# A change to a kernel

A Trainium2 kernel in raw Bass. Each change is traced through the code before it is run; then its result is given, and at the end why.

## The inputs

The reference program's inputs, by name, type and shape:

~~~text
L0_attn_a_x: float32 [16, 512, 256]
L0_attn_a_Wq: float32 [256, 256]
L0_attn_a_bq: float32 [256]
L0_attn_a_Wk: float32 [256, 256]
L0_attn_a_bk: float32 [256]
L0_attn_a_Wv: float32 [256, 256]
L0_attn_a_bv: float32 [256]
L0_attn_a_phase_bias: float32 [256]
L0_attn_b_hormone_vectors: float32 [2, 64]
L0_attn_b_norm_w: float32 [256]
L0_attn_b_in_proj_w: float32 [256, 1024]
L0_attn_b_conv_w: float32 [512, 4]
L0_attn_b_conv_b: float32 [512]
L0_attn_b_x_proj_w: float32 [512, 96]
L0_attn_b_dt_proj_w: float32 [64, 512]
L0_attn_b_dt_proj_b: float32 [512]
L0_attn_b_A_log: float32 [512, 16]
L0_attn_b_D: float32 [512]
L0_attn_b_out_proj_w: float32 [512, 256]
L0_ffn_expert_weights: float32 [2048, 2]
L0_ffn_expert_indices: int32 [2048, 2]
L0_ffn_w1_A: float32 [512, 256]
L0_ffn_w1_B: float32 [512, 1024]
L0_ffn_w2_A: float32 [512, 1024]
L0_ffn_w2_B: float32 [512, 256]
~~~

## The kernel

This version passes the check below. Parts that the changes do not touch are left out, as marked.

~~~python
import concourse.bass as bass
from concourse import mybir
from contextlib import ExitStack
import math
import numpy as np
F32 = mybir.dt.float32
I32 = mybir.dt.int32
F32R = mybir.dt.float32r
ALU = mybir.AluOpType
ACT = mybir.ActivationFunctionType
P = 128
EPS = 1e-5
# ... lines 13 to 15 left out
    def has(self, o):
        return not isinstance(self.base, int) or 0 <= 2 * self.base + self.j + o < self.items
# ... lines 18 to 25 left out
def run_steps(eng, emit, items, ahead, after=0):
# ... lines 27 to 34 left out
def attention(nc, x, wqkT, wvT, bqk, bv, phase, inv_wl, ident, x1):
    NB, S, D = x.shape
    TT, KT = S // P, D // P
# ... lines 38 to 42 left out
    with ExitStack() as ctx:
        def sb(name, shape, dt=F32):
            return ctx.enter_context(nc.sbuf_tensor("a_" + name, shape, dt))
        def sem(name):
            return ctx.enter_context(nc.semaphore("a_" + name))
# ... lines 48 to 80 left out
        ring = [ctx.enter_context(nc.psum_tensor(f"a_ring{r}", [P, 512], F32)) for r in range(2)]
# ... lines 82 to 110 left out
        def rows(t, b):
# ... lines 112 to 156 left out
        def _(dve):
# ... lines 158 to 168 left out
            def emit(st):
# ... lines 170 to 175 left out
                if st.has(1):
# ... lines 177 to 193 left out
                    nc.vector.scalar_tensor_tensor(out=rest[:, :, :], in0=turns[:, :, :], scalar=-C1,
                                                   in1=theta[:, :, :], op0=ALU.mult,
                                                   op1=ALU.add).then_inc(reduced, 1)
                    dve.wait_ge(reduced, 5 * b + 3)
                    nc.vector.scalar_tensor_tensor(out=rest[:, :, :], in0=turns[:, :, :], scalar=-C2,
                                                   in1=rest[:, :, :], op0=ALU.mult,
                                                   op1=ALU.add).then_inc(reduced, 1)
# ... lines 201 to 204 left out
                if st.has(2):
# ... lines 206 to 212 left out
                    for k in range(KT):
                        dve.wait_ge(xT_high, KT * b + k + 1)
                        nc.vector.tensor_tensor(xT_lo[h][:, k, :], ps_t[k][:, :], xT_hi[h][:, k, :].bitcast(F32),
                                                ALU.subtract).then_inc(xT_copied, 1)
                if st.has(3):
# ... lines 218 to 226 left out
                    nc.vector.tensor_scalar(var_eps[h][:, :], mv[h][:, :, 1], EPS, None,
                                            ALU.add).then_inc(var_done, 1)
# ... lines 229 to 358 left out
AXIS = mybir.AxisListType
ROUTE = {}
def expert_ffn(nc, tag, x, weights, indices, experts, w1aT, w1b, w2aT, w2b, ident):
    D = x.shape[2]
    TOK, TOPK = weights.shape
    ER, FF = w1b.shape
    E = experts.shape[1]
    R = ER // E
    TS = 256
    HS = TS // P
    NT, KT, FT = TOK // P, D // P, FF // P
    NC = TOPK * NT
    MT = (TOK * TOPK + E * (TS - 1)) // TS
    NH = MT * HS
    QF = FT // 2
# ... lines 374 to 389 stand in the diff
        def sb(name, shape, dt=F32):
            return ctx.enter_context(nc.sbuf_tensor(tag + name, shape, dt))
        def sem(name):
            held.append(nc.alloc_semaphore(tag + name))
            return held[-1]
        def psum(name, shape):
            return ctx.enter_context(nc.psum_tensor(tag + name, shape, F32))
# ... lines 397 to 403 stand in the diff
        w_2a = sb("w_2a", [P, FT, ER])
        w_2b = sb("w_2b", [P, E, D])
        neg_half = sb("neg_half", [P, HS])
        ps_up = [psum(f"ps_up{q}", [P, QF, TS]) for q in range(2)]
        ps_t = psum("ps_t", [P, KT, TS])
        ps_a = psum("ps_a", [P, 2, TS])
        ps_c = psum("ps_c", [P, 2, TS])
        ps_y = psum("ps_y", [P, HS, D])
        r_loaded = sem("r_loaded")
# ... lines 413 to 416 left out
        x_loaded = sem("x_loaded")
# ... lines 418 to 422 left out
        a_full, a_high, a_ready = sem("a_full"), sem("a_high"), sem("a_ready")
# ... lines 424 to 430 stand in the diff
        def load_weights(sp):
# ... lines 432 to 444 left out
        r_stored = sem("r_stored")
        if first:
            with ExitStack() as one:
                r_step, r_pairs, r_list = (sem(n) for n in ("r_step", "r_pairs", "r_list"))
                def rt(name, shape, dt=F32):
                    return one.enter_context(nc.sbuf_tensor(tag + "r_" + name, shape, dt))
                ex_sb = rt("experts", [P, E])
                g_i = rt("g_i", [P, NT, TOPK], I32)
                g_f = rt("g_f", [P, NT, TOPK])
                hit = rt("hit", [P, TOPK, NT, E])
                ones = rt("ones", [P, P])
                zero_first = rt("zero_first", [P, E, NC])
                run = rt("run", [P, P])
                before_p = rt("before_p", [P, P])
                count = rt("count", [P, E, NC])
                upto = rt("upto", [P, E, NC])
                tiles = rt("tiles", [P, E])
                ends = rt("ends", [P, E])
                base = rt("base", [P, E])
                place_e = rt("place_e", [P, NC, E])
                place = rt("place", [P, NC])
                row_hi = rt("row_hi", [P, NC])
                row_lo = rt("row_lo", [P, NC])
                column = rt("column", [P, 1])
                is_lo = rt("is_lo", [P, NC, P], F32R)
                is_hi = rt("is_hi", [P, NC, NH])
# ... lines 471 to 476 stand in the diff
                @block.sync
                def _(sp):
                    sp.dma_start(g_i[:, :, :], indices.rearrange("(t p) k -> p t k", p=P)).then_inc(r_loaded, 16)
                    sp.dma_start(ex_sb[:, :], experts).then_inc(r_loaded, 16)
                    sp.dma_start(id_sb[:, :], ident).then_inc(r_loaded, 16)
# ... lines 482 to 488 stand in the diff
                    nc.vector.memset(ones[:, :], 1.0).then_inc(r_step, 1)
# ... lines 490 to 492 left out
                    dve.wait_ge(r_loaded, 48)
                    nc.vector.tensor_copy(g_f[:, :, :], g_i[:, :, :]).then_inc(r_step, 1)
                    nc.vector.tensor_tensor_scan(run[:, :], ones[:, :], id_sb[:, :], 0.0, ALU.mult,
                                                 ALU.add).then_inc(r_step, 1)
                    dve.wait_ge(r_step, 5)
                    nc.vector.tensor_tensor(before_p[:, :], run[:, :], id_sb[:, :], ALU.subtract).then_inc(r_step, 1)
                    for k in range(TOPK):
                        nc.vector.tensor_tensor(hit[:, k, :, :], ex_sb[:, :].unsqueeze(1).to_broadcast([P, NT, E]),
                                                g_f[:, :, k:k + 1].to_broadcast([P, NT, E]),
                                                ALU.is_equal).then_inc(r_step, 1)
                    dve.wait_ge(r_step, 8)
                    nc.vector.tensor_tensor_scan(run[:, :], ones[:, :], ones[:, :], -1.0, ALU.mult,
                                                 ALU.add).then_inc(r_step, 1)
                    dve.wait_ge(r_pairs, 2)
                    nc.vector.tensor_copy(count[:, :, :], ps_c[:, 0, 0:NC * E].rearrange("p (c e) -> p e c", e=E))\
                        .then_inc(r_step, 1)
                    dve.wait_ge(r_step, 10)
                    nc.vector.tensor_tensor_scan(upto[:, :, :].rearrange("p e c -> p (e c)"),
                                                 zero_first[:, :, :].rearrange("p e c -> p (e c)"),
                                                 count[:, :, :].rearrange("p e c -> p (e c)"), 0.0, ALU.mult,
                                                 ALU.add).then_inc(r_step, 1)
                    dve.wait_ge(r_step, 11)
                    nc.vector.tensor_scalar(tiles[:, :], upto[:, :, NC - 1], 1.0 / TS, 0.5 - 0.5 / TS,
                                            ALU.mult, ALU.add).then_inc(r_step, 1)
                    dve.wait_ge(r_step, 12)
                    nc.vector.tensor_scalar(tiles[:, :], tiles[:, :], MAGIC, None, ALU.add).then_inc(r_step, 1)
                    dve.wait_ge(r_step, 13)
                    nc.vector.tensor_scalar(tiles[:, :], tiles[:, :], MAGIC, None, ALU.subtract).then_inc(r_step, 1)
                    dve.wait_ge(r_step, 14)
                    nc.vector.tensor_tensor_scan(ends[:, :], ones[:, 0:E], tiles[:, :], 0.0, ALU.mult,
                                                 ALU.add).then_inc(r_step, 1)
# ... lines 524 to 526 left out
                    nc.vector.tensor_tensor(base[:, :], ends[:, :], tiles[:, :], ALU.subtract).then_inc(r_step, 1)
                    nc.vector.tensor_tensor(place_e[:, :, :], upto[:, :, :].rearrange("p e c -> p c e"),
                                            ps_a[:, 0, 0:NC * E].rearrange("p (c e) -> p c e", e=E),
                                            ALU.add).then_inc(r_step, 1)
                    dve.wait_ge(r_step, 17)
                    nc.vector.tensor_scalar(base[:, :], base[:, :], float(TS), None, ALU.mult).then_inc(r_step, 1)
                    dve.wait_ge(r_step, 19)
                    nc.vector.tensor_tensor(place_e[:, :, :], place_e[:, :, :],
                                            base[:, :].unsqueeze(1).to_broadcast([P, NC, E]),
                                            ALU.add).then_inc(r_step, 1)
                    dve.wait_ge(r_step, 20)
                    nc.vector.tensor_tensor(place_e[:, :, :], place_e[:, :, :],
                                            hit[:, :, :, :].rearrange("p k t e -> p (k t) e"),
                                            ALU.mult).then_inc(r_step, 1)
                    dve.wait_ge(r_step, 21)
                    nc.vector.tensor_reduce(place[:, :], place_e[:, :, :], AXIS.X, ALU.add).then_inc(r_step, 1)
                    dve.wait_ge(r_pairs, 3)
                    nc.vector.tensor_copy(column[:, :], ps_t[:, 0, 0:1]).then_inc(r_step, 1)
# ... lines 545 to 551 stand in the diff
                    nc.vector.tensor_scalar(row_hi[:, :], row_hi[:, :], MAGIC, None, ALU.subtract).then_inc(r_step, 1)
                    dve.wait_ge(r_step, 26)
                    nc.vector.scalar_tensor_tensor(out=row_lo[:, :], in0=row_hi[:, :], scalar=-float(P),
                                                   in1=place[:, :], op0=ALU.mult, op1=ALU.add).then_inc(r_step, 1)
                    nc.vector.tensor_tensor(is_hi[:, :, :], run[:, 0:NH].unsqueeze(1).to_broadcast([P, NC, NH]),
                                            row_hi[:, :].unsqueeze(2).to_broadcast([P, NC, NH]),
                                            ALU.is_equal).then_inc(r_step, 1)
                    dve.wait_ge(r_step, 28)
# ... lines 560 to 587 stand in the diff
                    pairs = hit[:, :, :, :].rearrange("p k t e -> p (k t e)")
                    nc.tensor.matmul(ps_a[:, 0, 0:NC * E], before_p[:, :], pairs, start=True,
                                     stop=True).then_inc(r_pairs, 1)
                    nc.tensor.matmul(ps_c[:, 0, 0:NC * E], ones[:, :], pairs, start=True,
# ... lines 592 to 598 stand in the diff
                                               stop=(c == NC - 1))
                    ins.then_inc(r_pairs, 1)
        if not first:
            x_all = sb("x_all", [P, NT, D])
            y_back = sb("y_back", [P, NC, D])
# ... lines 604 to 607 left out
        xg = [sb(f"xg{r}", [P, HS, D]) for r in range(XR)]
        xn = [sb(f"xn{r}", [P, HS, D]) for r in range(2)]
        stats = sb("stats", [P, HS, 6])
        mv = [sb(f"mv{r}", [P, HS, 2]) for r in range(2)]
        var_eps = [sb(f"var_eps{r}", [P, HS]) for r in range(2)]
        rstd = [sb(f"rstd{r}", [P, HS]) for r in range(2)]
        xT = [sb(f"xT{r}", [P, KT, TS]) for r in range(2)]
# ... lines 615 to 643 stand in the diff
            sp.wait_ge(stored, 16 * NT)
        @block.gpsimd
        def _(pool):
            def fetch(j):
                if j >= XR:
                    pool.wait_ge(xn_ready, j - XR + 1)
                for h in range(HS):
                    n = HS * j + h
                    nc.gpsimd.indirect_dma_start(xg[j % XR][:, h, :], None, xf,
                                                 bass.IndirectOffsetOnAxis(slots[:, n:n + 1], 0))\
                        .then_inc(x_got[j % XR], 16)
            def power(j):
                r = j % 2
                pool.wait_ge(eps_added, j + 1)
                if j >= 2:
                    pool.wait_ge(xn_ready, j - 1)
                nc.gpsimd.tensor_tensor(rstd[r][:, :], var_eps[r][:, :], neg_half[:, :], ALU.pow).then_inc(rstd_done, 1)
            def stage(j):
                e = pool.value_load(owner[0:1, j:j + 1], min_val=0, max_val=E - 1)
                if j >= 2:
                    pool.wait_ge(a_full, j - 1)
                nc.gpsimd.tensor_copy(s_1a[j % 2][:, :, :],
                                      w_1a[:, :, bass.ds(e, 1), :, :].rearrange("p k a h r -> p k (a h r)"))\
                    .then_inc(s_ranked, 1)
                if j >= 2:
                    pool.wait_ge(down_done, 2 * j - 2)
# ... lines 670 to 675 stand in the diff
            fetch(0)
            fetch(1)
            power(0)
            power(1)
            for j in range(2, XR):
                fetch(j)
            pool.wait_ge(w_loaded, 16 * 2 * KT)
            stage(0)
            for j in range(MT):
                if j + 2 < MT:
                    power(j + 2)
                if j + XR < MT:
# ... lines 688 to 703 stand in the diff
            def measure(j):
                r = j % 2
                dve.wait_ge(x_got[j % XR], 16 * HS * (j // XR + 1))
                if j >= 2:
                    dve.wait_ge(rstd_done, j - 1)
                for h in range(HS):
                    nc.vector.bn_stats(stats[:, h, :], xg[j % XR][:, h, :])
                dve.drain()
                for h in range(HS):
# ... lines 713 to 715 left out
                nc.vector.tensor_scalar(var_eps[r][:, :], mv[r][:, :, 1], EPS, None, ALU.add).then_inc(eps_added, 1)
# ... lines 717 to 730 left out
            def low(j):
                dve.wait_ge(a_high, j + 1)
                nc.vector.tensor_tensor(a_split[j % 2][:, 1, :], ps_a[:, j % 2, :],
                                        a_split[j % 2][:, 0, :].bitcast(F32), ALU.subtract).then_inc(a_ready, 1)
# ... lines 735 to 739 left out
            def split(j):
# ... lines 741 to 744 left out
                nc.vector.tensor_tensor(s_lo[j % 2][:, :], w_1b[:, bass.ds(e, 1), :, :].rearrange("p a q f -> p (a q f)"),
                                        s_hi[j % 2][:, :].bitcast(F32), ALU.subtract).then_inc(s_split, 1)
            if not first:
                dve.wait_ge(r_loaded, 64)
# ... lines 749 to 756 left out
            for j in range(MT + 1):
                if j + 1 < MT:
# ... lines 759 to 761 left out
                if j + 2 < MT:
                    normalise(j + 2)
                if j + 1 < MT:
                    split(j + 1)
                    low(j + 1)
                if j + 3 < MT:
                    measure(j + 3)
            if first:
# ... lines 770 to 776 stand in the diff
                    nc.vector.scalar_tensor_tensor(out=x_all[:, t, :], in0=y_back[:, k * NT + t, :],
                                                   scalar=g_w[:, t, k:k + 1], in1=x_all[:, t, :], op0=ALU.mult,
                                                   op1=ALU.add).then_inc(added if k else weighed, 1)
        @block.scalar
        def _(act):
            def high(j):
# ... lines 783 to 785 left out
                nc.scalar.activation(a_split[j % 2][:, 0, :], ps_a[:, j % 2, :], ACT.Copy).then_inc(a_high, 1)
            def bend(j, q):
                act.wait_ge(up_done, 2 * j + q + 1)
                if j:
                    act.wait_ge(down_done, 2 * j + q - 1)
# ... lines 791 to 799 stand in the diff
                    act.wait_ge(up_done, 2 * j - 2)
                nc.scalar.activation(s_hi[j % 2][:, :], w_1b[:, bass.ds(e, 1), :, :].rearrange("p a q f -> p (a q f)"),
                                     ACT.Copy).then_inc(s_high, 1)
            if not first:
                act.wait_ge(r_loaded, 64)
# ... lines 805 to 807 left out
            for j in range(MT + 1):
                if j < MT:
                    bend(j, 0)
                if j + 1 < MT:
                    split(j + 1)
                if j < MT:
                    bend(j, 1)
                if j + 1 < MT:
# ... lines 816 to 819 left out
        def _(pe):
            if not first:
                pe.wait_ge(r_loaded, 64)
# ... lines 823 to 868 left out
            def back(j):
                e = pe.value_load(owner[0:1, j:j + 1], min_val=0, max_val=E - 1)
                pe.wait_ge(c_ready, j + 1)
                if j:
                    pe.wait_ge(y_ready, j)
# ... lines 874 to 897 left out
def mamba(nc, x_in, out, w_in, conv_w, conv_b, norm_w, w_x, w_dt, b_dt, a_log, d_skip, w_out,
          pick_bc, sum_n, ident):
    NB, S, D = x_in.shape
    DI = w_out.shape[0]
    K = conv_w.shape[2]
    R = w_dt.shape[0]
    RX = w_x.shape[1]
    N = (RX - R) // 2
    TT, KT, CT = S // P, D // P, DI // P
    CH, Q = 32, P // 32
    G = N // Q
    NP = N // 2
    TOK, TOPK = ROUTE["weights"].shape
    NTK = TOK // P
    TOKB = TOK // S
    YG = 4
# ... lines 914 to 946 left out
    order = [turn for i in sorted(TURNS) for turn in TURNS[i]]
# ... lines 948 to 952 left out
    with ExitStack() as ctx:
        def sb(name, shape, dt=F32):
            return ctx.enter_context(nc.sbuf_tensor("m_" + name, shape, dt))
        def sem(name):
            return ctx.enter_context(nc.semaphore("m_" + name))
# ... lines 958 to 984 left out
        up = sb("up", [P, 2, PAD + S])
# ... lines 986 to 999 left out
        state = sb("state", [P, RING, 2, S])
# ... lines 1001 to 1007 stand in the diff
        ex_x = bdiag[:, :, :, :].rearrange("p n t c -> p (n t c)").rearrange("p (t d) -> p t d", d=D)
        ps_d = [psum(f"ps_d{r}", [P, 2, S]) for r in range(2)]
        ps_y = psum("ps_y", [P, TT, P])
        ps_u = psum("ps_u", [P, S])
        ps_a = ps_y[:, 0, 0:CT * N]
        ps_f = [psum(f"ps_f{r}", [P, S]) for r in range(2)]
        bc_rows = nc.dram_tensor("m_bc_rows", [2, N, S], F32, kind="Internal").ap()
# ... lines 1015 to 1048 left out
        weighed = sem("weighed")
        summed = sem("summed")
# ... lines 1051 to 1057 stand in the diff
        placed, bias_set = sem("placed"), sem("bias_set")
        OVER = {"T": (hT_ready, KT), "U": (up_ready, CT), "V": (u_ready, CT), "Z": (z_ready, CT),
                "X": (xd_ready, 1), "B": (bt_ready, 1), "DT": (dt_part, CT), "DU": (duT_ready, CT),
                "Y": (gated, CT), "O": (o_added, 2)}
        def rows(t, b):
# ... lines 1063 to 1065 left out
        def load_x(sp, st):
            if st.has(1):
                sp.wait_ge(t_full, KT * st.item(2))
            sp.dma_start(xin[:, :, :], rows(x_in, st.item(2))).then_inc(xin_loaded, 16)
# ... lines 1070 to 1076 stand in the diff
            for dst, src in ((nw[:, :], norm_w), (cw[:, :, :], conv_w), (cb[:, :], conv_b),
                             (win[:, :, :], w_in.rearrange("(k p) e -> p k e", p=P))):
                sp.dma_start(dst, src).then_inc(w_loaded, 16)
            for dst, src in ((wx[:, :, :], w_x.rearrange("(k p) e -> p k e", p=P)), (wdt[0:R, :], w_dt)):
                sp.dma_start(dst, src).then_inc(v_loaded, 16)
# ... lines 1082 to 1087 stand in the diff
                return v if isinstance(v, int) else sp.snap(v)
            def c_pair(st, o, n):
# ... lines 1090 to 1097 left out
            def emit(st):
# ... lines 1099 to 1101 left out
                if st.has(-1):
# ... lines 1103 to 1105 left out
                    sp.dma_start(xw[:, :, :], rows(out, b)).then_inc(res_back, 16)
                if st.has(0):
                    c_pair(st, 0, NP - 1)
                if st.has(2) and st.has(1):
                    if ORDER[st.item(2)] < TOKB:
                        sp.wait_ge(ex_stored, 16 * (NTK // YG))
                    load_x(sp, st)
                if st.has(1) and not st.has(0):
                    for g in range(NTK // YG):
                        sp.wait_ge(ex_added, YG * (g + 1))
                        sp.dma_start(x_tok[YG * g * P:YG * (g + 1) * P, :].rearrange("(t p) d -> p t d", p=P),
                                     ex_x[:, YG * g:YG * (g + 1), :]).then_inc(ex_stored, 16)
# ... lines 1118 to 1124 left out
                if st.has(-1):
                    b = st.item(-1)
                    sp.wait_ge(o_added, 2 * b + 2)
                    sp.dma_start(rows(out, b), xw[:, :, :]).then_inc(stored, 16)
                if st.has(2):
                    b = st.item(2)
                    sp.wait_ge(res_made, b + 1)
                    sp.dma_start(rows(out, b), xw[:, :, :]).then_inc(res_stored, 16)
# ... lines 1133 to 1143 left out
                emit(Step(n // 2, n % 2, NB))
            sp.wait_ge(stored, 16 * NB)
# ... lines 1146 to 1158 stand in the diff
                if st.has(1):
                    pool.wait_ge(xh_ready, TT * b)
                nc.gpsimd.tensor_tensor(rrms[:, :], mv[:, :, 1], eps[:, :], ALU.add).then_inc(norm_step, 1)
                nc.gpsimd.tensor_tensor(res_shift[:, :], mv[:, :, 0], minus[:, :], ALU.mult).then_inc(norm_step, 1)
# ... lines 1163 to 1165 left out
                nc.gpsimd.tensor_tensor(rrms[:, :], rstd[:, :], rstd[:, :], ALU.mult).then_inc(norm_step, 1)
                nc.gpsimd.tensor_tensor(res_scale[:, :], rstd[:, :], minus[:, :], ALU.subtract).then_inc(norm_ready, 1)
                nc.gpsimd.tensor_tensor(res_shift[:, :], res_shift[:, :], rstd[:, :], ALU.mult).then_inc(norm_ready, 1)
                pool.wait_ge(norm_step, 7 * b + 4)
                nc.gpsimd.tensor_tensor(rrms[:, :], rrms[:, :], mv[:, :, 1], ALU.mult).then_inc(norm_step, 1)
                pool.wait_ge(norm_step, 7 * b + 5)
                nc.gpsimd.tensor_tensor(rrms[:, :], rrms[:, :], eps[:, :], ALU.add).then_inc(norm_step, 1)
# ... lines 1173 to 1176 left out
                nc.gpsimd.tensor_tensor(h_scale[:, :], rstd[:, :], rrms[:, :], ALU.mult).then_inc(norm_ready, 1)
                nc.gpsimd.tensor_tensor(h_shift[:, :], res_shift[:, :], rrms[:, :], ALU.mult).then_inc(norm_ready, 1)
            def finish_dt(st, o, k):
# ... lines 1180 to 1183 left out
                nc.gpsimd.tensor_tensor(sp_l[:, :], sp_l[:, :], sp_a[:, :], ALU.subtract).then_inc(sp_fix, 1)
                pool.wait_ge(sp_fix, n + 1)
                pool.wait_ge(dt_part, n + 1)
                nc.gpsimd.tensor_tensor(dt_sb[:, k % DR, :], dt_sb[:, k % DR, :], sp_l[:, :], ALU.add).then_inc(dt_ready, 1)
# ... lines 1188 to 1191 left out
                nc.gpsimd.tensor_tensor(du_sb[:, k % 2, :], dt_sb[:, k % DR, :], u_sb[h][:, k, :],
                                        ALU.mult).then_inc(du_ready, 1)
            def diagonal(st, o, n):
# ... lines 1195 to 1198 left out
                nc.gpsimd.tensor_tensor(bdiag[:, n // 2, :, :], id_sb[:, :].unsqueeze(1).to_broadcast([P, 2 * TT, P]),
                                        bt[h][:, 2 * n:2 * n + 2, :].rearrange("p n t -> p (n t)").unsqueeze(2)
                                        .to_broadcast([P, 2 * TT, P]), ALU.mult).then_inc(b_made[n // 2], 1)
            def emit(st):
                for i in range(UN):
                    if st.has(0):
# ... lines 1205 to 1209 left out
                        nc.gpsimd.tensor_tensor(s, s, c_all[:, n, :, :], ALU.mult).then_inc(weighed, 1)
# ... lines 1211 to 1213 left out
                        finish_dt(st, 1, (24, 30).index(i))
                    if i == 26 and st.has(1) and not st.has(0):
# ... lines 1216 to 1229 stand in the diff
            nc.vector.memset(neg_half[:, :], -0.5).then_inc(consts_set, 1)
            nc.vector.memset(minus[:, :], -1.0).then_inc(consts_set, 1)
# ... lines 1232 to 1246 left out
            for c in range(CT):
                for k in range(K):
# ... lines 1249 to 1255 stand in the diff
                nc.vector.scalar_tensor_tensor(out=ex_x[:, t, :], in0=ex_y[1][:, t, :], scalar=tok_w[:, t, 1:2],
                                               in1=ex_x[:, t, :], op0=ALU.mult, op1=ALU.add).then_inc(ex_added, 1)
            def dt_relu(st, o, k):
# ... lines 1259 to 1263 left out
                nc.vector.scalar_tensor_tensor(out=dt_sb[:, k % DR, :], in0=f_bank("DT", k)[:, :], scalar=0.0,
                                               in1=sp_e[:, :], op0=ALU.max, op1=ALU.add).then_inc(dt_part, 1)
            def y_read(st, o, c):
# ... lines 1267 to 1270 left out
                nc.vector.tensor_copy(y_sb[:, :, :], ps_y[:, :, :]).then_inc(y_out, 1)
            def gate(st, o, c):
# ... lines 1273 to 1276 left out
                nc.vector.scalar_tensor_tensor(out=f[:, :], in0=u_sb[h][:, c, :], scalar=dsk[:, c:c + 1],
                                               in1=f[:, :], op0=ALU.mult, op1=ALU.add).then_inc(skipped, 1)
                dve.wait_ge(skipped, n + 1)
                dve.wait_ge(z_ready, n + 1)
                nc.vector.tensor_tensor(z_sb[h][:, c, :], f[:, :], z_sb[h][:, c, :], ALU.mult).then_inc(gated, 1)
            def scale(st, o, i):
# ... lines 1283 to 1290 left out
                nc.vector.tensor_tensor(ps_d[0][:, :, :], ps_u[:, :].unsqueeze(1).to_broadcast([P, 2, S]),
                                        b_all[:, n // 2, :, :], ALU.mult).then_inc(scaled, 1)
            def emit(st):
                for i in range(UN):
                    if st.has(0):
# ... lines 1296 to 1301 left out
                        nc.vector.tensor_tensor_scan(state[:, r, :, :].rearrange("p n t -> p (n t)"),
                                                     decay[:, r, :, :].rearrange("p n t -> p (n t)"),
                                                     ps_d[i % 2][:, :, :].rearrange("p n t -> p (n t)"), 0.0,
                                                     ALU.mult, ALU.add).then_inc(scanned, 1)
# ... lines 1306 to 1315 left out
                    if i in (18, 24) and st.has(-1):
# ... lines 1317 to 1319 left out
                        nc.vector.tensor_tensor(xw[:, 2 * v:2 * v + 2, :], xw[:, 2 * v:2 * v + 2, :],
                                                f_bank("O", v)[:, :].rearrange("p (t d) -> p t d", d=D),
                                                ALU.add).then_inc(o_added, 1)
# ... lines 1323 to 1329 left out
                    if i == 11 and st.has(1) and not st.has(0):
                        dve.wait_ge(ex_loaded, 32)
# ... lines 1332 to 1340 left out
        def _(act):
# ... lines 1342 to 1345 left out
            nc.scalar.activation(aneg[:, :, :], aneg[:, :, :], ACT.Copy, scale=-1.0).then_inc(a_neg, 1)
# ... lines 1347 to 1349 left out
            nc.scalar.activation(wdt[RX:RX + 1, :], ps_u[RX:RX + 1, :], ACT.Copy).then_inc(bias_set, 1)
# ... lines 1351 to 1379 left out
            def to_duT(st, o, c):
# ... lines 1381 to 1384 left out
                nc.scalar.activation(duT[:, c % DR, :, :].rearrange("p t d -> p (t d)"), f_bank("DU", c)[:, :],
                                     ACT.Copy).then_inc(duT_ready, 1)
            def put_du(st, o, c):
# ... lines 1388 to 1391 left out
                nc.scalar.activation(ps_u[:, :], du_sb[:, c % 2, :], ACT.Copy).then_inc(du_put, 1)
# ... lines 1393 to 1414 left out
            def emit(st):
                for i in range(UN):
                    if i == 30 and st.has(1) and not st.has(0):
                        act.wait_ge(cleared, 1)
                        act.wait_ge(ex_stored, 16 * (NTK // YG))
# ... lines 1420 to 1630 left out
def kernel(**inputs):
# ... lines 1632 to 1634 left out
    NB, S, D = x.shape
# ... lines 1636 to 1641 left out
    R, CH, E = m["dt_proj_w"].shape[0], 32, 8
    Q = P // CH
    G = N // Q
    part = np.arange(P)
# ... lines 1646 to 1693 left out
~~~

## The check

Each version is built for the chip and then run in the instruction-level simulator with its race detector on. The run must end, and the outputs must be finite and agree with the reference within bounds. A version can fail by a data race, a semaphore race, a deadlock, NaN or inf, wrong values, a read of memory that it has not written, or a refusal by the build. The simulator fills memory that was never written with NaN and refuses most reads of bytes that still belong to an earlier tile.

## Change 1, to the kernel above

~~~diff
--- before.py
+++ after.py
@@ -374,16 +374,17 @@
     HF = FF // 2
     MAGIC = 1.5 * 2.0 ** 23
     XR = 4
+    YR = 3
     YG = 4
     xf = x.rearrange("b s d -> (b s) d")
     first = "slots" not in ROUTE
     if first:
         ROUTE["slots"] = nc.dram_tensor("r_slots", [P, NH], I32, kind="Internal").ap()
-        ROUTE["places"] = nc.dram_tensor("r_places", [P, NC], I32, kind="Internal").ap()
+        ROUTE["rows"] = nc.dram_tensor("r_rows", [P, NH], I32, kind="Internal").ap()
         ROUTE["owner"] = nc.dram_tensor("r_owner", [1, MT], I32, kind="Internal").ap()
         ROUTE["weights"] = weights
     held = []
-    y_rows = nc.dram_tensor(tag + "y_rows", [MT * TS, D], F32, kind="Internal").ap()
+    y_rows = nc.dram_tensor(tag + "y_rows", [P + TOK * TOPK, D], F32, kind="Internal").ap()
     if first:
         ROUTE["y_rows"] = y_rows
     with ExitStack() as ctx:
@@ -397,7 +398,7 @@
         id_sb = sb("ident", [P, P])
         g_w = sb("g_w", [P, NT, TOPK])
         slots = sb("slots", [P, NH], I32)
-        places = sb("places", [P, NC], I32)
+        pair_row = sb("pair_row", [P, NH], I32)
         owner = sb("owner", [1, MT], I32)
         w_1a = sb("w_1a", [P, KT, E, 2, R])
         w_1b = sb("w_1b", [P, E, 2, HF // 2])
@@ -424,7 +425,7 @@
         up_done, gelu_done, down_done = sem("up_done"), sem("gelu_done"), sem("down_done")
         c_ready = sem("c_ready")
         y_full, y_ready = sem("y_full"), sem("y_ready")
-        y_stored = [sem(f"y_stored{r}") for r in range(2)]
+        y_stored = [sem(f"y_stored{r}") for r in range(YR)]
         y_got = [sem(f"y_got{g}") for g in range(NT // YG)]
         weighed, added = sem("weighed"), sem("added")
         stored = sem("stored")
@@ -471,6 +472,8 @@
                 tok_hi = rt("tok_hi", [P, NC, 2, NH], F32R)
                 list_lo = rt("list_lo", [P, NH])
                 list_f = rt("list_f", [P, NH])
+                token_f = rt("token_f", [P, NH])
+                later = rt("later", [P, NH])
                 passed = rt("passed", [P, MT, E])
                 owner_f = rt("owner_f", [P, MT])
                 block = one.enter_context(nc.Block())
@@ -482,7 +485,7 @@
                     load_weights(sp)
                     sp.wait_ge(r_list, 3)
                     sp.dma_start(ROUTE["slots"], slots[:, :]).then_inc(r_stored, 16)
-                    sp.dma_start(ROUTE["places"], places[:, :]).then_inc(r_stored, 16)
+                    sp.dma_start(ROUTE["rows"], pair_row[:, :]).then_inc(r_stored, 16)
                     sp.dma_start(ROUTE["owner"], owner[:, :]).then_inc(r_stored, 16)
                 @block.vector
                 def _(dve):
@@ -545,7 +548,6 @@
                     dve.wait_ge(r_step, 22)
                     nc.vector.tensor_scalar(row_hi[:, :], place[:, :], 1.0 / P, 0.5 / P - 0.5,
                                             ALU.mult, ALU.add).then_inc(r_step, 1)
-                    nc.vector.tensor_copy(places[:, :], place[:, :]).then_inc(r_list, 1)
                     dve.wait_ge(r_step, 24)
                     nc.vector.tensor_scalar(row_hi[:, :], row_hi[:, :], MAGIC, None, ALU.add).then_inc(r_step, 1)
                     dve.wait_ge(r_step, 25)
@@ -560,28 +562,35 @@
                     nc.vector.tensor_tensor(is_lo[:, :, :], run[:, :].unsqueeze(1).to_broadcast([P, NC, P]),
                                             row_lo[:, :].unsqueeze(2).to_broadcast([P, NC, P]),
                                             ALU.is_equal).then_inc(r_step, 1)
-                    for k in range(TOPK):
-                        part = is_hi[:, k * NT:(k + 1) * NT, :]
-                        nc.vector.tensor_tensor(tok_hi[:, k * NT:(k + 1) * NT, 0, :], part,
-                                                run[:, 0:NT].unsqueeze(2).to_broadcast([P, NT, NH]),
-                                                ALU.mult).then_inc(r_step, 1)
+                    nc.vector.tensor_tensor(tok_hi[:, :, 0, :], is_hi[:, :, :],
+                                            run[:, 1:NC + 1].unsqueeze(2).to_broadcast([P, NC, NH]),
+                                            ALU.mult).then_inc(r_step, 1)
                     nc.vector.tensor_scalar(tok_hi[:, :, 1, :], is_hi[:, :, :], column[:, 0:1], None,
                                             ALU.mult).then_inc(r_step, 1)
                     nc.vector.tensor_tensor(passed[:, :, :], ends[:, :].unsqueeze(1).to_broadcast([P, MT, E]),
                                             run[:, 0:MT].unsqueeze(2).to_broadcast([P, MT, E]),
                                             ALU.is_le).then_inc(r_step, 1)
+                    dve.wait_ge(r_step, 32)
+                    nc.vector.tensor_reduce(owner_f[:, :], passed[:, :, :], AXIS.X, ALU.add).then_inc(r_step, 1)
                     dve.wait_ge(r_step, 33)
-                    nc.vector.tensor_reduce(owner_f[:, :], passed[:, :, :], AXIS.X, ALU.add).then_inc(r_step, 1)
-                    dve.wait_ge(r_step, 34)
                     nc.vector.tensor_scalar(owner[:, :], owner_f[0:1, :], float(E - 1), None,
                                             ALU.min).then_inc(r_list, 1)
                     dve.wait_ge(r_pairs, 4)
                     nc.vector.tensor_copy(list_lo[:, :], ps_y[:, 0, NH:2 * NH]).then_inc(r_step, 1)
-                    dve.wait_ge(r_step, 35)
+                    dve.wait_ge(r_step, 34)
                     nc.vector.scalar_tensor_tensor(out=list_f[:, :], in0=ps_y[:, 0, 0:NH], scalar=float(P),
                                                    in1=list_lo[:, :], op0=ALU.mult, op1=ALU.add).then_inc(r_step, 1)
-                    dve.wait_ge(r_step, 36)
-                    nc.vector.tensor_copy(slots[:, :], list_f[:, :]).then_inc(r_list, 1)
+                    dve.wait_ge(r_step, 35)
+                    nc.vector.tensor_scalar(token_f[:, :], list_f[:, :], float(P), 0.0, ALU.subtract,
+                                            ALU.max).then_inc(r_step, 1)
+                    nc.vector.tensor_scalar(later[:, :], list_f[:, :], float(P + TOK), float(TOK), ALU.is_ge,
+                                            ALU.mult).then_inc(r_step, 1)
+                    dve.wait_ge(r_step, 37)
+                    nc.vector.tensor_tensor(slots[:, :], token_f[:, :], later[:, :], ALU.subtract).then_inc(r_list, 1)
+                    nc.vector.tensor_scalar(list_lo[:, :], list_f[:, :], 0.0, column[:, 0:1], ALU.is_equal,
+                                            ALU.mult).then_inc(r_step, 1)
+                    dve.wait_ge(r_step, 38)
+                    nc.vector.tensor_tensor(pair_row[:, :], list_f[:, :], list_lo[:, :], ALU.add).then_inc(r_list, 1)
                 @block.tensor
                 def _(pe):
                     pe.wait_ge(r_step, 8)
@@ -592,7 +601,7 @@
                                      stop=True).then_inc(r_pairs, 1)
                     nc.tensor.matmul(ps_t[:, 0, 0:1], before_p[:, :], ones[:, 0:1], start=True,
                                      stop=True).then_inc(r_pairs, 1)
-                    pe.wait_ge(r_step, 32)
+                    pe.wait_ge(r_step, 31)
                     for c in range(NC):
                         ins = nc.tensor.matmul(ps_y[:, 0, 0:2 * NH], is_lo[:, c, :],
                                                tok_hi[:, c, :, :].rearrange("p a h -> p (a h)"), start=(c == 0),
@@ -615,29 +624,30 @@
         a_split = [sb(f"a_split{r}", [P, 2, TS], F32R) for r in range(2)]
         hid = [sb(f"hid{q}", [P, QF, TS]) for q in range(2)]
         c_sb = [sb(f"c_sb{r}", [P, TS]) for r in range(2)]
-        y_sb = [sb(f"y_sb{r}", [P, HS, D]) for r in range(2)]
+        y_sb = [sb(f"y_sb{r}", [P, HS, D]) for r in range(YR)]
         block = ctx.enter_context(nc.Block())
         @block.sync
         def _(sp):
             if not first:
                 sp.dma_start(slots[:, :], ROUTE["slots"]).then_inc(r_loaded, 16)
-                sp.dma_start(places[:, :], ROUTE["places"]).then_inc(r_loaded, 16)
+                sp.dma_start(pair_row[:, :], ROUTE["rows"]).then_inc(r_loaded, 16)
                 sp.dma_start(owner[:, :], ROUTE["owner"]).then_inc(r_loaded, 16)
                 sp.dma_start(id_sb[:, :], ident).then_inc(r_loaded, 16)
             if not first:
                 load_weights(sp)
-            for j in range(MT):
-                if j == MT // 2 and not first:
-                    sp.dma_start(g_w[:, :, :], weights.rearrange("(t p) k -> p t k", p=P)).then_inc(x_loaded, 16)
-                    sp.dma_start(x_all[:, :, :], xf[0:TOK, :].rearrange("(t p) d -> p t d", p=P)).then_inc(x_loaded, 16)
-                sp.wait_ge(y_ready, j + 1)
-                sp.dma_start(y_rows[j * TS:(j + 1) * TS, :].rearrange("(h p) d -> p h d", p=P),
-                             y_sb[j % 2][:, :, :]).then_inc(y_stored[j % 2], 16)
             if first:
                 sp.wait_ge(r_stored, 48)
-                for r in range(2):
-                    sp.wait_ge(y_stored[r], 16 * ((MT - r + 1) // 2))
                 return
+            sp.wait_ge(y_ready, MT // 2)
+            sp.dma_start(g_w[:, :, :], weights.rearrange("(t p) k -> p t k", p=P)).then_inc(x_loaded, 16)
+            sp.dma_start(x_all[:, :, :], xf[0:TOK, :].rearrange("(t p) d -> p t d", p=P)).then_inc(x_loaded, 16)
+            for r in range(YR):
+                sp.wait_ge(y_stored[r], 16 * HS * ((MT - r + YR - 1) // YR))
+            for g in range(NT // YG):
+                for k in range(TOPK):
+                    sp.dma_start(y_back[:, k * NT + g * YG:k * NT + (g + 1) * YG, :],
+                                 y_rows[P + k * TOK + g * YG * P:P + k * TOK + (g + 1) * YG * P, :]
+                                 .rearrange("(t p) d -> p t d", p=P)).then_inc(y_got[g], 16)
             for t in range(NT):
                 sp.wait_ge(added, t + 1)
                 sp.dma_start(xf[t * P:(t + 1) * P, :], x_all[:, t, :]).then_inc(stored, 16)
@@ -670,6 +680,12 @@
                 if j == 0:
                     pool.wait_ge(down_loaded, 48)
                 nc.gpsimd.tensor_copy(s_2a[j % 2][:, :, :], w_2a[:, :, bass.ds(e * R, R)]).then_inc(s_downed, 1)
+            def scatter(j):
+                pool.wait_ge(y_ready, j + 1)
+                for h in range(HS):
+                    n = HS * j + h
+                    nc.gpsimd.indirect_dma_start(y_rows, bass.IndirectOffsetOnAxis(pair_row[:, n:n + 1], 0),
+                                                 y_sb[j % YR][:, h, :], None).then_inc(y_stored[j % YR], 16)
             pool.wait_ge(consts_set, 1)
             if not first:
                 pool.wait_ge(r_loaded, 64)
@@ -688,16 +704,12 @@
                     fetch(j + XR)
                 if j + 1 < MT:
                     stage(j + 1)
-            if first:
-                return
-            for r in range(2):
-                pool.wait_ge(y_stored[r], 16 * ((MT - r + 1) // 2))
-            for t in range(NT):
-                for k in range(TOPK):
-                    c = k * NT + t
-                    nc.gpsimd.indirect_dma_start(y_back[:, c, :], None, y_rows,
-                                                 bass.IndirectOffsetOnAxis(places[:, c:c + 1], 0))\
-                        .then_inc(y_got[t // YG], 16)
+                if j >= 2:
+                    scatter(j - 2)
+            scatter(MT - 2)
+            scatter(MT - 1)
+            for r in range(YR):
+                pool.wait_ge(y_stored[r], 16 * HS * ((MT - r + YR - 1) // YR))
         @block.vector
         def _(dve):
             nc.vector.memset(neg_half[:, :], -0.5).then_inc(consts_set, 1)
@@ -770,7 +782,7 @@
                 return
             dve.wait_ge(x_loaded, 32)
             for t in range(NT):
-                dve.wait_ge(y_got[t // YG], 16 * TOPK * YG)
+                dve.wait_ge(y_got[t // YG], 16 * TOPK)
                 for k in range(TOPK):
                     if k:
                         dve.wait_ge(weighed, t + 1)
@@ -791,9 +803,9 @@
                 nc.scalar.activation(hid[q][:, :, :], ps_up[q][:, :, :], ACT.Gelu).then_inc(gelu_done, 1)
             def y_out(j):
                 act.wait_ge(y_full, j + 1)
-                if j >= 2:
-                    act.wait_ge(y_stored[j % 2], 16 * (j // 2))
-                nc.scalar.activation(y_sb[j % 2][:, :, :], ps_y[:, :, :], ACT.Copy).then_inc(y_ready, 1)
+                if j >= YR:
+                    act.wait_ge(y_stored[j % YR], 16 * HS * (j // YR))
+                nc.scalar.activation(y_sb[j % YR][:, :, :], ps_y[:, :, :], ACT.Copy).then_inc(y_ready, 1)
             def split(j):
                 e = act.value_load(owner[0:1, j:j + 1], min_val=0, max_val=E - 1)
                 if j >= 2:
@@ -1001,7 +1013,6 @@
         y_sb = sb("y", [P, TT, P])
         a_nat = sb("a_nat", [P, Q * CT, G])
         b_nat = sb("b_nat", [P, CT])
-        places = sb("places", [P, TOPK * NTK], I32)
         tok_w = sb("tok_w", [P, NTK, TOPK])
         ex_y = [t[:, :, :, :].rearrange("p r n s -> p (r n s)").rearrange("p (t d) -> p t d", d=D)
                 for t in (decay, state)]
@@ -1051,7 +1062,7 @@
         y_out = sem("y_out")
         res_back = sem("res_back")
         stored = sem("stored")
-        ex_listed, ex_loaded = sem("ex_listed"), sem("ex_loaded")
+        ex_loaded = sem("ex_loaded")
         ex_got = [sem(f"ex_got{g}") for g in range(NTK // YG)]
         ex_weighed, ex_added, ex_stored = sem("ex_weighed"), sem("ex_added"), sem("ex_stored")
         cleared = sem("cleared")
@@ -1070,7 +1081,6 @@
         block = ctx.enter_context(nc.Block())
         @block.sync
         def _(sp):
-            sp.dma_start(places[:, :], ROUTE["places"]).then_inc(ex_listed, 16)
             load_x(sp, Step(-1, 0, NB))
             for dst, src in ((id_sb[:, :], ident), (a_nat[:, :, :], a_log), (b_nat[:, :], b_dt)):
                 sp.dma_start(dst, src).then_inc(a_loaded, 16)
@@ -1082,6 +1092,11 @@
             for dst, src in ((tok_w[:, :, :], ROUTE["weights"].rearrange("(t p) k -> p t k", p=P)),
                              (ex_x, x_tok[0:TOK, :].rearrange("(t p) d -> p t d", p=P))):
                 sp.dma_start(dst, src).then_inc(ex_loaded, 16)
+            for g in range(NTK // YG):
+                for k in range(TOPK):
+                    sp.dma_start(ex_y[k][:, YG * g:YG * (g + 1), :],
+                                 ROUTE["y_rows"][P + k * TOK + YG * g * P:P + k * TOK + YG * (g + 1) * P, :]
+                                 .rearrange("(t p) d -> p t d", p=P)).then_inc(ex_got[g], 16)
             for dst, src in ((wout[:, :, :], w_out.rearrange("(k p) e -> p k e", p=P)), (dsk[:, :], d_skip)):
                 sp.dma_start(dst, src).then_inc(o_loaded, 16)
             def count(v):
@@ -1146,13 +1161,6 @@
         @block.gpsimd
         def _(pool):
             pool.wait_ge(consts_set, 3)
-            pool.wait_ge(ex_listed, 16)
-            def fetch(t):
-                for k in range(TOPK):
-                    c = k * NTK + t
-                    nc.gpsimd.indirect_dma_start(ex_y[k][:, t, :], None, ROUTE["y_rows"],
-                                                 bass.IndirectOffsetOnAxis(places[:, c:c + 1], 0))\
-                        .then_inc(ex_got[t // YG], 16)
             def norm(st):
                 b = st.item(2)
                 pool.wait_ge(mv_done, b + 1)
@@ -1216,14 +1224,8 @@
                         pool.wait_ge(ex_stored, 16 * (NTK // YG))
                     if i in (26, 28) and st.has(1):
                         diagonal(st, 1, i - 25)
-                    if i == 13 and st.has(2) and not st.has(1):
-                        for t in range(YG // 2):
-                            fetch(t)
                     if i == 13 and st.has(2):
                         norm(st)
-                    if i == 13 and st.has(2) and not st.has(1):
-                        for t in range(YG // 2, NTK):
-                            fetch(t)
             run_steps(pool, emit, NB, 2, 1)
         @block.vector
         def _(dve):
@@ -1249,7 +1251,7 @@
                     nc.vector.tensor_scalar(tap[:, c, k, :], id_sb[:, :], cw[:, c, k:k + 1], None,
                                             ALU.mult).then_inc(set_up, 1)
             def add_experts(t):
-                dve.wait_ge(ex_got[t // YG], 16 * TOPK * YG)
+                dve.wait_ge(ex_got[t // YG], 16 * TOPK)
                 nc.vector.scalar_tensor_tensor(out=ex_x[:, t, :], in0=ex_y[0][:, t, :], scalar=tok_w[:, t, 0:1],
                                                in1=ex_x[:, t, :], op0=ALU.mult, op1=ALU.add).then_inc(ex_weighed, 1)
                 dve.wait_ge(ex_weighed, t + 1)
~~~

### Trace

1. Hunks, in order.
- `YR = 3` is added. DRAM `r_places` [P, NC] becomes `r_rows` [P, NH]. `y_rows` goes from MT*TS rows to P + TOK*TOPK rows.
- SBUF `places` becomes `pair_row` [P, NH] int32. `y_stored` has three semaphores. Routing temporaries `token_f` and `later` are added.
- Routing on VectorE: the `places` copy goes, one `tok_hi` multiply replaces two, the waits are renumbered, and `slots` and `pair_row` are derived from `list_f`. The TensorE wait goes from 32 to 31.
- `y_sb` becomes three buffers. SP no longer stores y. In the non-first call it reads `y_rows` back with plain DMAs.
- GpSimd gains `scatter(j)`, two indirect stores per tile, and loses the final gathers. The VectorE wait on `y_got` becomes 16*TOPK. `y_out` uses `j % YR`.
- mamba: `places`, `ex_listed` and the pool `fetch` go. SP loads `ex_y` with plain DMAs on `ex_got`, and its wait becomes 16*TOPK.

2. Do the new `r_step` numbers hold? The passing code has `dve.wait_ge(r_step, 28)` ahead of `is_lo`. There `is_lo` is 29, `tok_hi` 30 and 31 (TOPK = 2, as the two hits 7 and 8 show), the column product 32 and `passed` 33, which agrees with the old waits 32 and 33. Now `is_lo` is 29, `tok_hi[...,0,:]` 30, the column product 31, `passed` 32, `owner_f` 33, `list_lo` 34, `list_f` 35, `token_f` 36, `later` 37, and the rewrite of `list_lo` 38. The waits 32, 33, 34, 35, 37 and 38 each follow the producer they need, and TensorE's 31 covers both halves of `tok_hi`. The Trainium skill's VectorE page says a same-engine read after write needs a semaphore, and each such read has one. The rewrite of `list_lo` comes after wait 35, when `list_f` has finished reading it. Closed.

3. `r_list`: old increments were `places`, owner and `slots`; new ones are owner, `slots` and `pair_row`. SP's `wait_ge(r_list, 3)` therefore still covers all three stores. Closed.

4. Are the values right? The second scan starts at -1 over ones, so `run[i] = i` and `run[:, 1:NC+1]` is 1..NC. A slot holding pair (c, p) gets `list_f = 128*(c+1) + p`. With c = k*NT + t this is P + k*TOK + t*P + p. An empty slot gives 0. Token: `max(list_f - P, 0)`, minus TOK when `list_f >= P + TOK`. For k=0, t=0, p=5: 133, token 5. For k=1, t=0, p=5: 133+TOK, token 5. Empty: max(-128, 0) = 0, so it fetches token 0, finite. The readback `y_rows[P + k*TOK + g*YG*P : ...]` with `(t p) d -> p t d` matches. The largest row is P + TOK*TOPK - 1, inside the tensor. Closed.

5. New operands: `tensor_scalar` with an immediate and `column[:, 0:1]` is in fp32 SBUF. `tensor_tensor` with int32 output writes exact small integers, as the old `tensor_copy` to `slots` did. No PSUM operand reaches GpSimd. Growth is one `y_sb` buffer plus small routing arrays; the total cannot be formed from the printed lines.

6. `y_sb` reuse. `y_out(3)` waits `y_stored[0] >= 16*HS*1 = 32`, both stores of tile 0. `y_out(4)` waits on slot 1, and `y_out(6)` waits 64 on slot 0. The stores of tile 3 follow `y_ready >= 4`, hence follow the wait of `y_out(3)`, so no two tiles' increments mix on one semaphore. The final count `(MT - r + 2)//3` is the number of j with j % 3 = r. Closed.

7. Deadlock? The store of tile j-3 is issued in pool iteration j-1 behind `power(j+1)`, `fetch(j+3)` and `stage(j)`. These need `eps_added` j+2, `xn_ready` j, `a_full` j-1 and `down_done` 2j-2. None of those is tile j's `y_out`. At j=3 the pool needs tile 1's down products, before `y_out(3)`. The scatter's own `y_ready` wait is for tile j-3. The remaining TensorE order is left out, but no printed wait closes a cycle.

8. Who writes `pair_row` before the scatter? In the first call it is the routing block, complete before the main block. In the other call it is SP's load, with pool waiting `r_loaded >= 64` for four DMAs. Closed.

9. Which DRAM rows do two scatters share? Pairs are distinct, so filled slots never collide. Empty slots take `pair_row = 0 + column[p]`, and `column[p] = p`, from the strict lower count. Inside one DMA the dump rows 0..127 are distinct, which meets the Trainium skill's DMA rule on unique indices. Across DMAs they are not: every column n whose slot at partition p is empty writes row p of the same `y_rows`.

10. Do such columns exist on every run? MT*256 is at least TOK*TOPK + E*255 - 255, so with E experts there are at least (E-1)*255 empty slots. With E = 8 (`R, CH, E = ..., 32, 8`) that is 1785 empty slots over 128 partitions. By count alone some partition has two empty columns, so one dump row is written by several scatters whatever the routing.

11. Does anything order those writes? In `scatter(j)` the h=0 and h=1 DMAs are issued back to back with no wait. Between tiles the only wait is `pool.wait_ge(y_ready, j + 1)`. Through `y_out(j)` this implies the stores of j-3 and earlier are complete, never those of j-1 or j-2. So six stores can be outstanding. Columns 2j and 2j+1 of an unused last tile are both wholly empty: both write rows 0..127, unordered. When an expert's rows fill at most 128 of its last tile, h=1 is empty and can meet a neighbour too. At the end, `scatter(MT - 2)` and `scatter(MT - 1)` follow one another the same way.

12. Could the shared queue order them? The Trainium skill's DMA page says two DMAs through the same engine are not ordered: a later descriptor may complete while an earlier write has not, and only the completion semaphore orders them. The data in the dump rows is never read (all readbacks start at P), so values stay right; yet the two writes to one DRAM row remain unordered. If the indirect destination is taken as all of `y_rows`, the overlap is larger still. The suspicion stands.

13. Readback: SP waits for all three `y_stored` totals before reading `y_rows`, and each `y_got[g]` gets TOPK DMAs, 32 = 16*TOPK. In the first call pool waits all totals before its block ends, so mamba reads settled rows. Closed.

14. mamba: `ex_y` aliases `decay` and `state`, now filled in SP's prologue. The printed consumers come after `ex_got`, and ScalarE waits `ex_stored` and `cleared` at i == 30. Any prologue use of those buffers is left out. `ex_listed` is gone with its only printed wait.

15. Weighing: counts, indices, buffers and readback all close. The one open point is the write-after-write on dump rows 0..127 among scatters in flight, present under any routing, harmless to values but ordered by nothing. The forecast is a data race in the first expert call; the remaining doubt is whether the detector follows indirect DRAM destinations on one queue.

Verdict before the run: it fails with a data race (chance of passing: 40 in 100).

### Result

The version failed with a data race.

~~~text
RaceCondition: Single-core race (core 0)
WRITE(f1_y_rows) without proper synchronization with prior op WRITE(f1_y_rows) that updates f1_y_stored2 to 16, but this WRITE only waited on f1_y_stored2 >= 0. Both are SDMA packets (numbered per (queue, engine) ring, over the whole run, in the order their producers registered them): prior is packet #22 on SWDGE queue 0 (qPoolDynamic) engine 5; current is packet #23 on SWDGE queue 0 (qPoolDynamic) engine 5: same ring (engine 5), but no packet from #22 up to (not including) #23 carries DMB or WB, and a bit on the later packet itself orders nothing before it. Remedy: DMB or WB on the earlier pa [cut]
Prior Instruction I-2752 :  PL DMACopy out=[dt.float32@f1_y_rows_set:[[256, 4224], [1, 256]]] in=[dt.float32@f1_y_sb2_set:[[512, 128], [1, 256]], dt.int32@f1_pair_row_set+4:[[46, 128], [1, 1]], R[Pool_last_index_2750]] queue=qPoolDynamic mode=Copy oob_is_err=True cce_op=AluOpType.bypass single_packet=False ant_dge_precooked=False  update:S[f1_y_stored2]+=16
Current Instruction I-2755 :  PL DMACopy out=[dt.float32@f1_y_rows_set:[[256, 4224], [1, 256]]] in=[dt.float32@f1_y_sb2_set+256:[[512, 128], [1, 256]], dt.int32@f1_pair_row_set+5:[[46, 128], [1, 1]], R[Pool_last_index_2753]] queue=qPoolDynamic mode=Copy oob_is_err=True cce_op=AluOpType.bypass single_packet=False ant_dge_precooked=False  update:S[f1_y_stored2]+=16
~~~

## Trying a fix

Steps 9 to 11 found it: `+4` and `+5` on `f1_pair_row_set` are columns 4 and 5, tile 2's two stores, packets #22 and #23, both counted on `f1_y_stored2`. The message is cut in its remedy. Empty slots need a dump row per column and partition, which also covers cross-tile pairs.

~~~diff
--- before.py
+++ after.py
@@ -385,5 +385,5 @@
         ROUTE["weights"] = weights
     held = []
-    y_rows = nc.dram_tensor(tag + "y_rows", [P + TOK * TOPK, D], F32, kind="Internal").ap()
+    y_rows = nc.dram_tensor(tag + "y_rows", [P + TOK * TOPK + NH * P, D], F32, kind="Internal").ap()
     if first:
         ROUTE["y_rows"] = y_rows
@@ -588,7 +588,11 @@
                     dve.wait_ge(r_step, 37)
                     nc.vector.tensor_tensor(slots[:, :], token_f[:, :], later[:, :], ALU.subtract).then_inc(r_list, 1)
-                    nc.vector.tensor_scalar(list_lo[:, :], list_f[:, :], 0.0, column[:, 0:1], ALU.is_equal,
-                                            ALU.mult).then_inc(r_step, 1)
+                    nc.vector.tensor_scalar(list_lo[:, :], run[:, NC + 1:NC + 1 + NH], float(P), column[:, 0:1],
+                                            ALU.mult, ALU.add).then_inc(r_step, 1)
                     dve.wait_ge(r_step, 38)
+                    nc.vector.scalar_tensor_tensor(out=list_lo[:, :], in0=list_f[:, :], scalar=0.0,
+                                                   in1=list_lo[:, :], op0=ALU.is_equal,
+                                                   op1=ALU.mult).then_inc(r_step, 1)
+                    dve.wait_ge(r_step, 39)
                     nc.vector.tensor_tensor(pair_row[:, :], list_f[:, :], list_lo[:, :], ALU.add).then_inc(r_list, 1)
                 @block.tensor
~~~

An empty slot (n, p) now gets row `128 * (NC + 1 + n) + p`, above all pair rows, so no two stores share a row. `NH` is 46 and `NC` 32, so `run` is read up to column 78 and the top row, 10111, is exact in fp32. `r_step` gains one count, waited at 39. SBUF is unchanged; DRAM grows. The risk left is a later fault that this stop hid, likely in mamba's prologue loads. Chance of passing: 80 in 100.

The patched version passed the check.

The pass bears out separate dump rows as a cure: stores still overlap with no added wait, and they need none, since no two name one row. No part of the change is given up; the cost is `NH * P` more DRAM rows, with rows 0 to 127 unused. A completion wait before each store in `scatter` would serve too. The remark on mamba's prologue rested on left-out lines. The patched version was not run on a chip.

## Why change 1 failed

The deciding rule stands in the message and on the Trainium skill's DMA page: a shared ring does not order two DMAs' writes, so writes to one row need a completion wait. Before the change SP stored each tile to its own rows, `j * TS` onward.

On a chip the order is undefined, but by the code filled rows are distinct and both readers start at row P, so no result changes (not run).

The trace in hindsight. Steps 9 to 12 decided it, and hold in repeated dump rows, no completion wait, and a ring that does not order writes.

Step 11 is false in "Between tiles the only wait is `pool.wait_ge(y_ready, j + 1)`": `power`, `fetch` and `stage` also wait, on `eps_added`, `xn_ready`, `a_full` and `down_done`. None of these waits for a store of the two preceding tiles, so its six outstanding stores stand.

The runs settle that the checker follows indirect DRAM writes on one queue, and that it compares the rows named rather than the whole tensor: the patched version passed with the same stores still unordered. Steps 7 and 14 rested partly on left-out lines.

To carry over. When gathers are replaced by indirect stores whose padding slots share dump rows, look for two columns that name the same row. Give each padding slot a row that no other store in flight names, or require the earlier store's full completion count before the later store, even on one queue and even if nobody reads the row.
